# A change to a kernel

A Trainium2 kernel in raw Bass. Each change is traced through the code before it is run; then its result is given, and at the end why.

## The inputs

From the reference program:

~~~python
kernel_name = 'mk_cond_resid_d4_seqx_r8_71c83c'
~~~

The reference program's inputs, by name, type and shape:

~~~text
x: float32 [128, 32, 256]
itok_B_1_198: int32 [128]
itok_Bx257_0_4111: int32 [128, 257]
itok_B_37_3939: int32 [128]
itok_B_0_7: int32 [128]
itok_B_0_6: int32 [128]
L0_cond_weights: float32 [200, 32, 32]
L1_cond_Wq: float32 [256, 256]
L1_cond_Wk: float32 [128, 256]
L1_cond_Wv: float32 [128, 256]
L1_cond_Wo: float32 [256, 256]
L1_cond_q_norm_scale: float32 [32]
L1_cond_k_norm_scale: float32 [32]
L1_cond_k_blocks: float32 [4112, 4, 16, 32]
L1_cond_v_blocks: float32 [4112, 4, 16, 32]
L2_cond_weights: float32 [8, 32, 32]
L3_cond_W: float32 [256, 256]
L3_cond_A: float32 [8, 16, 256]
L3_cond_Bm: float32 [8, 256, 16]
L3_cond_scalings: float32 [8]
~~~

## The kernel

This version passes the check below. Parts that the changes do not touch are left out, as marked.

~~~python
import math
from contextlib import ExitStack
import concourse.bass as bass
from concourse import mybir
# ... lines 5 to 11 stand in the diff
    B, C, T = x.shape
    NBLK = table.shape[1]
    POOL_BLOCKS, G, BLOCK, HD = k_blocks.shape
    H = wq.shape[0] // HD
    HPG = H // G
    KVD = G * HD
    WINDOW = 128
    W = 11
    WP = 12
    KEYS = W * BLOCK
    GB = 8
    ROWS = GB * W
    NG = B // GB
    TB = 128 // C
    NT = B // TB
    NS = (C + BLOCK - 2) // BLOCK + 1
    NW = NS * B
    HB = BLOCK // 2
    HK = HB * W
# ... lines 31 to 36 left out
    HALF = HD // 2
# ... lines 38 to 45 left out
    w2_d = nc.dram_tensor("w2_picked", [B, C * C], f32, kind="Internal").ap()
    new_d = nc.dram_tensor("written_blocks", [NW * BLOCK, 2 * KVD], f32, kind="Internal").ap()
# ... lines 48 to 50 left out
    with ctx:
        def sb(name, shape, dt=f32):
            return ctx.enter_context(nc.sbuf_tensor(name, shape, dt))
        def sem(name):
            return ctx.enter_context(nc.semaphore(name))
        room = sb("blocks_room", [128, 4 * BLOCK * ROWS])
        turned = room[:, 0:2 * BLOCK * ROWS].rearrange("p (i f w o) -> p i f w o", i=2, o=BLOCK, w=W)
# ... lines 58 to 65 stand in the diff
        vroom = sb("v_room", [128, GB * 2 * KVD])
        vg = [half[0:HK, :].rearrange("p (f c d) -> p f c d", f=GB, c=2)
              for half in (room[:, vg_at:vg_at + GB * 2 * KVD], vroom)]
        wnat = room[:, 0:20 * 128].rearrange("p (i d) -> p i d", i=20)
        same = room[:, 20 * 128:20 * 128 + NS * NW].rearrange("p (s w) -> p s w", s=NS)
        later_at = 20 * 128 + NS * NW
        later_or_same = room[:, later_at:later_at + (2 * NS - 1) * 128].rearrange("p (s b) -> p s b", b=128)
        pick_at = later_at + (2 * NS - 1) * 128
        wpick = [room[:, pick_at:pick_at + C * C], proom[:, 0:C * C]]
        kv = room[:, vg_at:vg_at + 8 * 2 * KVD].rearrange("p (u c) -> p u c", u=8)
        x1s = [vroom[:, T * u:T * u + T] for u in range(4)]
        q1s = [vroom[:, T * u:T * u + T] for u in range(4, 8)]
        xT = [troom[:, T * i:T * i + T].rearrange("p (c t) -> p c t", c=2) for i in range(2)]
        eroom = sb("end_room", [128, 5 * NT * HALF])
# ... lines 80 to 94 stand in the diff
        part_i = sb("part_i", [128, 1], i32)
        part = sb("part", [128, 6])
        part_m = sb("part_m", [128, 6], i32)
        in_tile = sb("in_tile", [128, TB])
# ... lines 99 to 101 left out
        mask_sel = sb("mask_sel", [128, TB, 128], bf16)
        halfpow = sb("halfpow", [128, H])
        inv = sb("inv", [128, HALF])
        kvlen_i = sb("kvlen_i", [128, 1], i32)
        cond_i = sb("cond_i", [128, 1], i32)
# ... lines 107 to 125 left out
        crow = sb("crow", [128, NW])
        rowid = sb("rowid", [128, NS * BLOCK])
        off_bits = sb("off_bits", [128, 4])
        moved = sb("moved", [128, 2, NS * BLOCK])
# ... lines 130 to 135 stand in the diff
        rtmp = sb("rtmp", [128, 2, W])
        g_idx = sb("g_idx", [128, 4], i32)
        spread = sb("spread", [128, 3, 128])
        gspread = sb("gspread", [128, 2, GB, W])
        tok_idx = sb("tok_idx", [128, NT], i32)
# ... lines 141 to 143 left out
        rd_idx = sb("rd_idx", [128, 2, NG], i32)
        adiag = sb("adiag", [128, 128])
        amask = sb("amask", [128, B])
# ... lines 147 to 159 stand in the diff
        xin = [sb(f"xin{i}", [128, T]) for i in range(4)]
# ... lines 161 to 169 stand in the diff
        rrec = sb("rrec", [128, 4, HPG])
        ps = [ctx.enter_context(nc.psum_tensor(f"bank{i}", [128, 512], f32)) for i in range(8)]
        ps_s, ps_p, ps_o, ps_m = ps[0:2], [ps[2], ps[4]], ps[5], [ps[6], ps[7], ps[3]]
        s_len, s_tab, s_cond, s_subj, s_adapt = (sem(n) for n in ("len_in", "table_in", "cond_in", "subj_in", "adapt_in"))
        s_gain, s_scal = sem("gain_in"), sem("scal_in")
        s_wk, s_wq, s_wo, s_w3, s_ab = (sem(n) for n in ("wkv_in", "wq_in", "wo_in", "w3_in", "ab_in"))
        s_pick = [sem("w0_picked_in"), sem("w2_picked_in")]
        s_pickw = [sem("w0_picked_out"), sem("w2_picked_out")]
        s_bd = [sem("bd0_in"), sem("bd2_in")]
        s_xin = [sem(f"x_in{i}") for i in range(4)]
        s_q = [sem(f"q_in{i}") for i in range(2)]
        s_vst = [sem(f"values_out{i}") for i in range(2)]
        s_vin = [sem(f"values_in{i}") for i in range(2)]
        s_spill = [sem(f"x1_out{i}") for i in range(4)]
        s_x1 = [sem(f"x1_in{i}") for i in range(4)]
        s_bg = [sem(f"base_in{i}") for i in range(4)]
        s_bs = [sem(f"base_out{i}") for i in range(2)]
        s_scat = [sem(f"tokens_out{i}") for i in range(8)]
        s_gold = [sem(f"old_in{i}") for i in range(2)]
        s_gnew = [sem(f"new_in{i}") for i in range(2)]
        s_out = [sem(f"out_done{i}") for i in range(2)]
        s_cchain = sem("constant_made")
        s_dset = sem("setup_op")
        s_wrow, s_later, s_places, s_relay, s_reads = (sem(n) for n in ("wrow_ps", "later_ps", "positions_ps", "relay_ps", "reads_ps"))
        s_wt, s_wtc, s_trig, s_perm, s_w3i = (sem(n) for n in ("weights_turned", "weights_copied", "trig_ready", "base_permuted", "w3_plus_i"))
        s_zero, s_zfill, s_crow = sem("old_zeroed"), sem("second_blocks_zeroed"), sem("crow_ps")
        s_order = [sem(f"old_reordered{i}") for i in range(2)]
        s_gix = [sem("old_index_staged"), sem("new_index_staged")]
        s_look, s_passed, s_sp_passed = sem("slot_looked_up"), sem("pool_passed"), sem("sync_passed")
        s_l0, s_xtc, s_tr1, s_kvp, s_kvc, s_qc, s_x1c = (
            sem(n) for n in ("l0_done", "x1T_copied", "x1_turned", "kvq_projected", "kv_copied", "q_copied", "x1_copied"))
        s_kr, s_ms, s_rstd, s_rope = (sem(n) for n in ("k_roped", "ms_ready", "rstd_ready", "rope_op"))
# ... lines 202 to 207 stand in the diff
        block = ctx.enter_context(nc.Block())
        mark = {}
        cmark_iota, cmark_ones, cmark_bd, cmark_masks = 5, 6, 7, 10
        cmark_all = cmark_masks + 4 + HALF
# ... lines 212 to 216 left out
        FIN = {3: ("x2", 7), 0: ("x3", 8), 1: ("xa", 9), 2: ("x4", 10)}
# ... lines 218 to 232 left out
        for k in range(-8, LAST + 1):
            for step in prep_steps(k):
                bank = (served[0] + served[1]) % 2
# ... lines 236 to 245 left out
        def rope_of_pair(pair):
            return pair + {12: 1}.get(pair, 2) if isinstance(pair, int) and pair >= 12 else pair
        def rope_of_tile(tile):
            return 12 + 2 * tile if isinstance(tile, int) and tile < 2 else NT // 2 + tile
        def misc(step, it):
            bank, before = place[step]
            return bank, before + PER_LOOP[bank] * it
        def await_bank(eng, step, it):
            bank, before = misc(step, it)
            if not isinstance(before, int) or before > 0:
                eng.wait_ge(s_empty[bank], before)
        def await_step(eng, step, it):
            bank, before = misc(step, it)
            eng.wait_ge(s_full[bank], before + 1)
        def await_copied(eng, step, it):
            bank, before = misc(step, it)
            eng.wait_ge(s_empty[bank], before + 1)
        def await_keys(eng, grp, it):
            last = {place[(f"k{i}", grp)][0]: (f"k{i}", grp) for i in range(4)}
            for step in last.values():
                await_copied(eng, step, it)
        def reordered_piece(i, which, piece):
# ... lines 268 to 273 stand in the diff
            with eng.Fori(0, LOOPS) as it:
                for k in range(8, 24):
# ... lines 276 to 279 left out
        def _(dve):
            v = nc.vector
            done = [0]
            def put(ins):
                done[0] += 1
                ins.then_inc(s_dset, 1)
            def settled():
                dve.wait_ge(s_dset, done[0])
# ... lines 288 to 397 left out
            later = ps[7][:, 0:NS * (BLOCK + 1)].rearrange("p (s c) -> p s c", s=NS)
# ... lines 399 to 406 left out
            mark["owner"] = done[0]
            for s in range(NS):
                put(v.tensor_scalar(dest[:, BLOCK * s:BLOCK * s + BLOCK], later[:, s, 0:BLOCK], 0.0, DROP, ALU.is_gt, ALU.mult))
# ... lines 410 to 417 stand in the diff
            put(v.tensor_scalar(own[:, :], own[:, :], -1.0, float(BLOCK), ALU.add, ALU.mult))
            settled()
            for s in range(NS):
                put(v.tensor_scalar(rowid[:, BLOCK * s:BLOCK * s + BLOCK], iota[:, 0:BLOCK], own[:, s:s + 1], None, ALU.add))
            settled()
            put(v.tensor_tensor(dest2[:, :], dest[:, :], rowid[:, :], ALU.add))
            settled()
            src, width = dest2[:, :], NS * BLOCK
            for i, bit in enumerate((3, 2, 1, 0)):
                width -= 2 ** bit
                at = tok[:, 0, 0:C] if bit == 0 else moved[:, i % 2, 0:width]
                width = C if bit == 0 else width
                put(v.tensor_tensor(step_up[:, 0:width], src[:, 2 ** bit:2 ** bit + width], src[:, 0:width], ALU.subtract))
                settled()
                put(v.scalar_tensor_tensor(at, step_up[:, 0:width], off_bits[:, bit:bit + 1], src[:, 0:width], ALU.mult, ALU.add))
                settled()
                src = at
            for f in range(TB):
# ... lines 436 to 443 stand in the diff
            put(v.tensor_scalar(gain[:, :, :], gain[:, :, :], 1.0, None, ALU.add))
            settled()
            put(v.tensor_scalar(ngain[:, :, :], gain[:, :, :], -1.0, None, ALU.mult))
            dve.wait_ge(s_relay, 1)
# ... lines 448 to 453 stand in the diff
            def rotate(src, cos_t, sin_t, index, i, parts=(0, 1), look=None):
                outer, inner = src.shape[1:3]
                def shaped(ap):
                    return ap.rearrange("p (a h d) -> p a h d", a=outer, d=HD)
                def cut(ap, lo, hi):
                    return ap[:, :, :, lo:hi]
                def over_heads(ap, lo, hi):
                    one = ap[:, :, lo:hi].unsqueeze(2) if ap.shape[1] == outer else ap[:, :, lo:hi].unsqueeze(1)
                    return one.broadcast_to([128, outer, inner, hi - lo])
                first = ROPE * index
                if 0 in parts:
                    v.tensor_tensor(shaped(rp[:, 0, :]), src, src, ALU.mult).then_inc(s_rope, 1)
                    if look is not None:
                        look_up_half(look[0], look[1])
                    dve.wait_ge(s_rope, first + 1)
                    v.tensor_reduce(rms[:, i, 0, :], rp[:, 0, :].rearrange("p (h d) -> p h d", d=HD), AX.X, ALU.add).then_inc(s_rope, 1)
                    if look is not None:
                        look_up_half(look[0], look[1] + 1)
                    dve.wait_ge(s_rope, first + 2)
                    v.tensor_scalar(rms[:, i, 1, :], rms[:, i, 0, :], 1.0 / HD, EPS, ALU.mult, ALU.add).then_inc(s_ms, 1)
                    v.tensor_tensor(shaped(rp[:, 1, :]), src, over_heads(cos_t, 0, HD), ALU.mult).then_inc(s_rope, 1)
                if 1 in parts:
                    v.tensor_tensor(cut(shaped(rp[:, 2, :]), 0, HALF), cut(src, HALF, HD), over_heads(sin_t, 0, HALF), ALU.mult).then_inc(s_rope, 1)
                    v.tensor_tensor(cut(shaped(rp[:, 2, :]), HALF, HD), cut(src, 0, HALF), over_heads(sin_t, HALF, HD), ALU.mult).then_inc(s_rope, 1)
                    if look is not None:
                        look_up_half(look[0], look[1] + 2)
                    dve.wait_ge(s_rope, first + 5)
                    v.tensor_tensor(rp[:, 3 + i, :], rp[:, 1, :], rp[:, 2, :], ALU.add).then_inc(s_rope, 1)
            def scale_by_rstd(dst, dst_sem, index, i):
# ... lines 483 to 486 left out
                v.tensor_tensor(dst, rp[:, 3 + i, :].rearrange("p (a h d) -> p a h d", a=outer, d=HD), per_head, ALU.mult).then_inc(dst_sem, 1)
            def look_up_half(it, h):
                at = bass.ds(6 * it + h // 2, 1)
# ... lines 490 to 495 left out
                else:
                    v.scalar_tensor_tensor(hjunk[:, :], wrow[:, :], blk[:, at_blk], crow[:, :], ALU.is_equal, ALU.mult,
                                           accum_out=hits[:, at]).then_inc(s_look, 1)
            def parity_of_pair(it, p):
                return rope_of_pair(4 * it + p) % 2 if isinstance(it, int) else p % 2
            def keys_of(p):
                return kv[:, 2 * (p % 4):2 * (p % 4) + 2, 0:KVD].rearrange("p a (h d) -> p a h d", d=HD)
# ... lines 503 to 516 stand in the diff
                              n % 2 if n >= 2 else rope_of_tile(n) % 2)
            rotate_keys(0, 0)
            with dve.Fori(0, 2) as it:
# ... lines 520 to 559 left out
            mark["amask"] = done[0]
# ... lines 561 to 567 left out
            for i in range(2):
                dve.wait_ge(s_gold[i], 32)
                for piece in range(4):
# ... lines 571 to 576 stand in the diff
                v.scalar_tensor_tensor(pen[n0 % 2][:, :], keypos[:, :], tok_lo[:, bass.ds(n, 1)], pen_hi[:, :],
                                       ALU.is_le, ALU.add).then_inc(s_pen, 1)
            def slot(it, k):
                b = 16 * it + k
                if k == -8:
                    make_pen(0, 0)
                if 0 <= k < B:
# ... lines 584 to 589 stand in the diff
                        await_step(dve, (kind, n), it)
                        o = 4 * int(kind[1])
                        v.tensor_copy(kT[n % 2][:, :, :, o:o + 4].rearrange("p f w o -> p o f w"),
                                      ps_m[bank][:, 0:4 * ROWS].rearrange("p (o f w) -> p o f w", o=4, w=W)).then_inc(s_empty[bank], 1)
# ... lines 594 to 617 left out
                        v.tensor_copy(*reordered_piece(i, 0, piece)).then_inc(s_order[i], 1)
                for kind, n in fin_step(k):
                    bank, _ = misc((kind, n), it)
# ... lines 621 to 630 stand in the diff
                if 0 <= k < B:
                    dve.wait_ge(s_exp, b + 1)
                    v.reciprocal(rrec[:, k % 4, :], rsum[:, k % 4, :]).then_inc(s_rec, 1)
# ... lines 634 to 636 left out
                    for h in range(HPG):
                        last = v.tensor_scalar(pn[k % 2][:, h, :], pex[k % 2][:, h, :], rrec[:, k % 4, h:h + 1], None, ALU.mult)
                    last.then_inc(s_pn, 1)
            run_slots(dve, slot)
        @block.gpsimd
        def _(pool):
# ... lines 643 to 683 left out
            pool.wait_ge(s_dset, mark["base"])
            pool.wait_ge(s_zero, 2)
            pool.wait_ge(s_zfill, 16)
            pool.wait_ge(s_pickw[0], 16)
# ... lines 688 to 693 left out
            for r in range(2):
                at = wnat[:, 12 + 3 * r, :]
                pool.tensor_tensor(out=at, in0=at, in1=ident[:, :], op=ALU.add).then_inc(s_w3i, 1)
# ... lines 697 to 704 left out
            def pair(it, p, following):
                tile0, u0, index = 8 * it + 2 * p, 2 * p, 4 * it + p
                for u in (u0, u0 + 1):
# ... lines 708 to 710 left out
                    pool.tensor_copy(kv_idx[:, u:u + 1], tok_idx[:, bass.ds(tile0 + (u - u0), 1)]).then_inc(s_tix, 1)
# ... lines 712 to 787 left out
        def _(sp):
# ... lines 789 to 830 left out
            sp.wait_ge(s_pickw[1], 16)
            for u in range(4):
                sp.wait_ge(s_spill[u], 32 * (NT // 4))
            for i in range(2):
                sp.wait_ge(s_rope, ROPE * rope_of_tile(i) + ROPE)
                sp.dma_start(qs[i][:, :], q_d[i + 2, :, :]).then_inc(s_q[i], 16)
            for u in range(4):
                sp.dma_start(xin[u][:, :], x1_d[u, :, :]).then_inc(s_x1[u], 16)
            for f in range(TB):
                sp.dma_start(bd[C * f:C * f + C, :, C * f:C * f + C],
                             w2_d.rearrange("(n f) (c d) -> f c n d", f=TB, d=C)[f]).then_inc(s_bd[1], 16)
            def slot(it, k):
                grp = k // 8 + 1
                for n in rotated_tiles(k - 2):
                    if n + 2 < NT:
                        sp.wait_ge(s_rope, ROPE * rope_of_tile(4 * it + n) + ROPE)
# ... lines 847 to 862 left out
                for kind, n in fin_step(k):
                    if kind == "x2" and n + 4 < NT:
                        await_copied(sp, (kind, n), it)
                        sp.dma_start(xin[n % 4][:, :], x1_d[4 * it + n + 4, :, :]).then_inc(s_x1[n % 4], 16)
                    if kind == "x4":
                        await_copied(sp, (kind, n), it)
                        sp.dma_start(out_t[4 * it + n, :, :], x4s[n % 2][:, :]).then_inc(s_out[n % 2], 16)
# ... lines 870 to 873 left out
        def _(act):
# ... lines 875 to 877 left out
            for i in range(2):
                a.activation(old[i][:, :, :].rearrange("p k c -> p (k c)"), zcol[:, :].broadcast_to([128, 2 * G * BLOCK * HD]), ACT.Copy).then_inc(s_zero, 1)
# ... lines 880 to 882 left out
            act.dma_start(gain[:, 0, :], qscale.partition_broadcast(128)).then_inc(s_gain, 16)
            act.dma_start(gain[:, 1, :], kscale.partition_broadcast(128)).then_inc(s_gain, 16)
            act.dma_start(scal_col[:, :], s3.rearrange("(a u) -> a u", u=1).broadcast_to([NA, RANK])).then_inc(s_scal, 16)
            for at, w, s_w in ((4, wq, s_wq), (8, wo, s_wo), (12, w3, s_w3)):
                for r in range(2):
                    rows = w[128 * r:128 * r + 128, :]
                    if w is wo:
                        for h in range(HPG):
                            act.dma_start(wnat[:, at + 2 * r + h, :].rearrange("p (g d) -> p g d", g=G),
                                          rows.rearrange("o (g h d) -> o g h d", g=G, h=HPG)[:, :, h, :]).then_inc(s_w, 16)
                    else:
                        act.dma_start(wnat[:, at + 2 * r:at + 2 * r + 2, :], rows.rearrange(halves, c=2)).then_inc(s_w, 16)
            act.dma_start(wnat[:, 16:18, :], a3.rearrange("a r (c d) -> (a r) c d", c=2)).then_inc(s_ab, 16)
            for c in range(2):
                act.dma_start(wnat[:, 18 + c, :].rearrange("p (a r) -> p a r", a=NA),
                              b3[:, 128 * c:128 * c + 128, :].rearrange("a o r -> o a r")).then_inc(s_ab, 16)
# ... lines 899 to 905 stand in the diff
            act.wait_ge(s_trig, 1)
            a.activation(trig[:, 0, :, :], trig[:, 0, :, :], ACT.Sin, scale=0.5).then_inc(s_trig, 1)
# ... lines 908 to 910 left out
            a.activation(trig[:, 0, :, :], trig[:, 0, :, :], ACT.Copy, scale=-2.0, bias=1.0).then_inc(s_trig, 1)
            def permute_base(i, j):
                act.wait_ge(s_bg[2 * i + j], 16)
                a.activation(new[i][:, :, j, :].rearrange("p o (g d) -> p g o d", g=G),
                             old[i][:, j, :].rearrange("p (g o d) -> p g o d", g=G, o=BLOCK), ACT.Copy).then_inc(s_perm, 1)
# ... lines 916 to 918 left out
            def copy_x1T(n, u):
# ... lines 920 to 922 left out
                a.activation(xT[u % 2][:, :, :].rearrange("p c t -> p (c t)"), ps[u % 2][:, 0:T], ACT.Copy).then_inc(s_xtc, 1)
            def copy_kv_x1(n, u, turn):
                if turn is not None:
                    act.wait_ge(s_scat[u], 16 * turn)
                act.wait_ge(s_kvp, n + 1)
                a.activation(kv[:, u, :], ps[4 + u % 2][:, 0:2 * KVD], ACT.Copy).then_inc(s_kvc, 1)
                if turn is not None or u >= 4:
                    act.wait_ge(s_spill[u % 4], 32 * (2 * (0 if turn is None else turn) + u // 4))
                a.activation(x1s[u % 4][:, :], ps[2 + u % 2][:, 0:T], ACT.Copy).then_inc(s_x1c, 1)
                a.activation(q1s[u % 4][:, :], ps[4 + u % 2][:, 2 * KVD:2 * KVD + T], ACT.Copy).then_inc(s_qc, 1)
            def eight(n0, turn, last):
                for u in range(8):
                    if not (last and u == 7):
                        copy_x1T(n0 + u + 1, u + 1)
# ... lines 937 to 945 stand in the diff
            eight(0, None, False)
# ... lines 947 to 952 stand in the diff
                for piece in range(4):
                    a.activation(*reordered_piece(i, 1, piece), ACT.Copy).then_inc(s_order[i], 1)
            def slot(it, k):
                b = 16 * it + k
# ... lines 957 to 969 stand in the diff
                        await_step(act, (kind, n), it)
                        a.activation(x4s[n % 2][:, :], ps_m[bank][:, 0:T], ACT.Copy).then_inc(s_empty[bank], 1)
                if k in (0, 1):
                    for piece in (2 * k, 2 * k + 1):
# ... lines 974 to 977 left out
                        a.activation(*reordered_piece(0, 1, piece), ACT.Copy).then_inc(s_order[0], 1)
                if 0 <= k < B:
# ... lines 980 to 982 left out
                    for h in range(HPG):
                        last = a.activation(pex[k % 2][:, h, :], ps_s[k % 2][:, h * KEYS:(h + 1) * KEYS], ACT.Exp,
                                            bias=nmax[:, k % 4, h:h + 1], accum_out=rsum[:, k % 4, h:h + 1])
                    last.then_inc(s_exp, 1)
                if 0 <= k - 1 < B:
# ... lines 988 to 990 left out
                    a.activation(pT[(k - 1) % 2][:, :, :, :].rearrange("p c h t -> p (c h t)"), ps_p[(k - 1) % 2][0:HK, :],
                                 ACT.Copy).then_inc(s_ptc, 1)
                for kind, n in prep_steps(k):
                    bank, _ = misc((kind, n), it)
                    m = ps_m[bank]
                    if kind == "qT":
                        await_step(act, (kind, n), it)
                        for g in range(G):
                            rows = slice(HD * g, HD * g + HD)
                            last = a.activation(
                                qbd[n // 2 % 2][rows, TB * (n % 2):TB * (n % 2) + TB, :, C * g:C * g + C],
                                m[rows, 0:HPG * 128].rearrange("p (h f t) -> p f h t", h=HPG, f=TB), ACT.Copy, scale=SCALE)
                        last.then_inc(s_empty[bank], 1)
            run_slots(act, slot)
        @block.tensor
        def _(pe):
            mm, turn_over = nc.tensor.matmul, nc.tensor.transpose
            def turn_weights(i, bank):
                o = bank[:, :].rearrange("p (c o) -> p c o", c=2)
                for c in range(2):
                    for r in range(2):
                        dst = o[:, c, 128 * r:128 * r + 128]
                        if i == 0:
                            src = wnat[:, 2 * r + c, :]
                        elif i == 4:
                            src = wnat[:, 16 + 2 * c + r, :]
                        else:
                            src = wnat[:, 4 * i + 2 * r + c, :]
                        last = turn_over(dst, src, ident[:, :])
                last.then_inc(s_wt, 1)
            def row_in_every_partition(s_done):
                mm(ps[6][:, 0:NW], ones[:, :], diag[:, :, :].rearrange("p s b -> p (s b)"), start=True, stop=True).then_inc(s_done, 1)
            def relay(rows, bank):
                for at, i in enumerate(rows):
                    last = mm(bank[:, NT * at:NT * at + NT], spread[:, i, :], of_tile[:, :], start=True, stop=True)
                return last
            pe.wait_ge(s_cchain, cmark_ones)
            pe.wait_ge(s_dset, mark["diag"])
            row_in_every_partition(s_wrow)
            pe.wait_ge(s_dset, mark["positions"])
            relay((1, 2), ps[5]).then_inc(s_places, 1)
            pe.wait_ge(s_wk, 32)
            turn_weights(0, ps[0])
            pe.wait_ge(s_dset, mark["same"])
            for s in range(NS):
                for t in range(NS):
                    last = mm(ps[7][:, s * (BLOCK + 1):(s + 1) * (BLOCK + 1)], same[:, t, 128 * s:128 * s + 128], valid[:, t, :],
                              start=(t == 0), stop=(t == NS - 1))
# ... lines 1039 to 1050 stand in the diff
                if not isinstance(n, int) or n >= 2:
                    pe.wait_ge(s_xtc, n - 1)
                for c in range(2):
                    last = mm(ps[u % 2][:, 128 * c:128 * c + 128], xin[u % 4][:, 128 * c:128 * c + 128],
                              bd[:, bass.ds(n, 1), :].rearrange("p a b -> p (a b)"), start=True, stop=True)
                last.then_inc(s_l0, 1)
            def project(n, u):
                pe.wait_ge(s_xtc, n + 1)
                if not isinstance(n, int) or n >= 2:
# ... lines 1060 to 1062 left out
                for c in range(2):
                    last = turn_over(ps[2 + u % 2][:, 128 * c:128 * c + 128], xT[u % 2][:, c, :], ident[:, :])
                last.then_inc(s_tr1, 1)
                for c in range(2):
                    mm(ps[4 + u % 2][:, 0:2 * KVD], xT[u % 2][:, c, :], wkvT[:, c, :], start=(c == 0), stop=(c == 1))
                for c in range(2):
                    last = mm(ps[4 + u % 2][:, 2 * KVD:2 * KVD + T], xT[u % 2][:, c, :], wqT[:, c, :], start=(c == 0), stop=(c == 1))
                last.then_inc(s_kvp, 1)
            def eight(n0, turn, last):
                for u in range(8):
                    if not (last and u == 7):
                        first_stage(n0 + u + 1, (u + 1) % 8, turn + (u + 1) // 8)
                    project(n0 + u, u)
# ... lines 1076 to 1093 stand in the diff
                   start=True, stop=True)
            mm(ps[7][:, 128:128 + B], ones[:, :], adiag[:, :], start=True, stop=True).then_inc(s_reads, 1)
            eight(NT - 8, NT // 8 - 1, True)
            pe.wait_ge(s_xtc, NT)
            pe.wait_ge(s_kvc, NT)
            pe.wait_ge(s_x1c, NT)
# ... lines 1100 to 1105 stand in the diff
                if kind == "qT":
                    pe.wait_ge(s_qrd, 4 * it + n + 1)
                    await_bank(pe, (kind, n), it)
                    for h in range(HPG):
                        last = turn_over(m[:, 128 * h:128 * h + 128],
                                         qr[n % 2][:, 128 * h:128 * h + 128], ident[:, :])
                if kind[0] == "k":
# ... lines 1113 to 1116 left out
                    for o in range(4):
                        last = turn_over(m[:, ROWS * o:ROWS * o + ROWS], new[i][0:ROWS, o0 + o, 0, :], ident[0:ROWS, 0:ROWS])
                if kind == "x2":
# ... lines 1120 to 1149 stand in the diff
                        await_copied(pe, ("qT", n), it)
                        pe.wait_ge(s_pen, 4 * it + n + 1)
                    if f == 0:
# ... lines 1153 to 1155 left out
                    for h in range(HPG):
                        dst = ps_s[k % 2][:, h * KEYS:(h + 1) * KEYS]
                        mm(dst, qbd[grp % 2][:, f, h, :], kT[grp % 2][:, f, :, :].rearrange("p w o -> p (w o)"), start=True, stop=False)
                        last = mm(dst, mask_sel[:, k % 4, :], pen[n % 2][:, :], start=False, stop=True)
                    last.then_inc(s_qk, 1)
                for kind, n in fin_step(k):
                    misc_step(it, kind, n)
                if 0 <= k - 1 < B:
# ... lines 1164 to 1166 left out
                    for c in range(2):
                        for h in range(HPG):
                            last = turn_over(ps_p[(k - 1) % 2][0:HK, (HPG * c + h) * 128:(HPG * c + h + 1) * 128],
                                             pn[(k - 1) % 2][:, h, HK * c:HK * c + HK], ident[:, :])
                    last.then_inc(s_pt, 1)
                for kind, n in prep_steps(k):
                    misc_step(it, kind, n)
                if 0 <= k - 2 < B:
# ... lines 1175 to 1178 left out
                    if kb % 4 == 0 and kb >= 4:
                        pe.wait_ge(s_oc, 4 * it + kb // 4)
                    col = HPG * C * (kb % 4)
                    for c in range(2):
                        for g in range(G):
                            last = mm(ps_o[HD * g:HD * g + HD, col:col + HPG * C], vg[kb // GB % 2][:, kb % GB, c, HD * g:HD * g + HD],
                                      pT[kb % 2][:, c, :, C * g:C * g + C], start=(c == 0), stop=(c == 1))
                    last.then_inc(s_pv, 1)
# ... lines 1187 to 1208 left out
~~~

## The check

Each version is built for the chip and then run in the instruction-level simulator with its race detector on. The run must end, and the outputs must be finite and agree with the reference within bounds. A version can fail by a data race, a semaphore race, a deadlock, NaN or inf, wrong values, a read of memory that it has not written, or a refusal by the build. The simulator fills memory that was never written with NaN and refuses most reads of bytes that still belong to an earlier tile.

## Change 1, to the kernel above

~~~diff
--- before.py
+++ after.py
@@ -5,7 +5,7 @@
 def cond_resid_kernel(
     nc, x, cond, table, kvlen, subj, adapt, w0, wq, wk, wv, wo, qscale, kscale, k_blocks, v_blocks, w2, w3, a3, b3, s3, out
 ):
-    f32, bf16, i32 = mybir.dt.float32, mybir.dt.bfloat16, mybir.dt.int32
+    f32, f32r, bf16, i32 = mybir.dt.float32, mybir.dt.float32r, mybir.dt.bfloat16, mybir.dt.int32
     ALU = mybir.AluOpType
     ACT = mybir.ActivationFunctionType
     AX = mybir.AxisListType
@@ -58,8 +58,8 @@
         kT = [turned[:, i] for i in (0, 1)]
         vg_at = 2 * BLOCK * ROWS
         qs = [room[:, vg_at + GB * 2 * KVD + T * i:vg_at + GB * 2 * KVD + T * i + T] for i in range(2)]
-        proom = sb("p_room", [128, 4 * HPG * KEYS])
-        probs = proom[:, :].rearrange("p (i h k) -> p i h k", i=4, h=HPG)
+        proom = sb("key_tables_room", [128, 2 * NT * HD])
+        probs = proom[:, 0:4 * HPG * KEYS].rearrange("p (i h k) -> p i h k", i=4, h=HPG)
         pex, pn = [probs[:, i] for i in (0, 1)], [probs[:, i] for i in (2, 3)]
         troom = sb("pT_room", [128, 2 * 2 * HPG * 128])
         pT = [troom[0:HK, 512 * i:512 * i + 512].rearrange("p (c h t) -> p c h t", c=2, h=HPG) for i in range(2)]
@@ -80,15 +80,13 @@
         ang = eroom[:, 0:NT * HALF].rearrange("p (n i) -> p n i", i=HALF)
         turns = eroom[:, NT * HALF:2 * NT * HALF].rearrange("p (n i) -> p n i", i=HALF)
         trig = eroom[:, 3 * NT * HALF:5 * NT * HALF].rearrange("p (j n i) -> p j n i", j=2, i=HALF)
-        x2s, x4s = [[eroom[:, T * i:T * i + T] for i in (j, j + 1)] for j in (0, 2)]
-        x3T = [eroom[:, T * i:T * i + T].rearrange("p (c t) -> p c t", c=2) for i in (4, 5)]
-        oT = [eroom[:, T * i:T * i + T].rearrange("p (h f t) -> p h f t", h=HPG, f=TB) for i in (6, 7)]
-        xam = [eroom[:, T * 8 + 128 * i:T * 8 + 128 * i + 128] for i in range(2)]
+        x4s = [eroom[:, T * i:T * i + T] for i in range(2)]
+        qr = [eroom[:, T * i:T * i + T] for i in (2, 3)]
+        x2s, xam, pen_hi = eroom[:, 4 * T:5 * T], eroom[:, 5 * T:5 * T + 128], eroom[:, 6 * T:6 * T + KEYS]
         zcol = sb("zcol", [128, 1])
         exp_of_zero = sb("exp_of_zero", [128, 1])
         ident = sb("ident", [128, 128])
         ones = sb("ones", [128, 128])
-        iota_i = sb("iota_i", [128, NW], i32)
         iota = sb("iota", [128, NW])
         key_i = sb("key_i", [128, KEYS], i32)
         keypos = sb("keypos", [128, KEYS])
@@ -130,6 +128,7 @@
         step_up = sb("step_up", [128, NS * BLOCK])
         tok = sb("tok", [128, 4, C])
         base_idx = sb("base_idx", [128, 2], i32)
+        iota_i = crow[:, :].bitcast(i32)
         hits = sb("hits", [128, WP])
         hjunk = sb("hjunk", [128, NW])
         rd = sb("rd", [128, 2, W])
@@ -147,13 +146,16 @@
         scal_col = sb("scal_col", [128, 1])
         gain = sb("gain", [128, 2, HD])
         ngain = sb("ngain", [128, 2, HD])
-        ctab = sb("ctab", [128, 2, NT, HD])
-        stab = sb("stab", [128, 2, NT, HD])
+        ctab = [sb("query_cosines", [128, NT, HD]), proom[:, 0:NT * HD].rearrange("p (n d) -> p n d", d=HD)]
+        stab = [sb("query_sines", [128, NT, HD]), proom[:, NT * HD:].rearrange("p (n d) -> p n d", d=HD)]
         wkvT = sb("wkvT", [128, 2, 2 * KVD])
         wqT = sb("wqT", [128, 2, T])
-        woT = sb("woT", [128, HPG, T])
-        w3T = sb("w3T", [128, 2, T])
-        abT = sb("abT", [128, 2, T])
+        bT = sb("bT", [128, T])
+        woT = [sb(f"woT_{part}", [128, HPG, T], f32r) for part in ("high", "rest")]
+        w3T = [sb(f"w3T_{part}", [128, 2, T], f32r) for part in ("high", "rest")]
+        aT = [sb(f"aT_{part}", [128, T], f32r) for part in ("high", "rest")]
+        oT = [sb(f"oT_{part}", [128, HPG, TB, C], f32r) for part in ("high", "rest")]
+        x3T = [sb(f"x3T_{part}", [128, 2, 128], f32r) for part in ("high", "rest")]
         bd = sb("bd", [128, NT, 128])
         old = [sb(f"old{i}", [128, 2, G * BLOCK * HD]) for i in range(2)]
         new = [sb(f"new{i}", [128, BLOCK, 2, KVD]) for i in range(2)]
@@ -161,9 +163,7 @@
         kv_idx = sb("kv_idx", [128, 8], i32)
         rp = sb("rp", [128, 5, T])
         rms = sb("rms", [128, 2, 3, H])
-        qr = [sb(f"qr{i}", [128, T]) for i in range(2)]
         qbd = [sb(f"qbd{i}", [128, GB, HPG, 128]) for i in range(2)]
-        pen_hi = sb("pen_hi", [128, KEYS])
         pen = [sb(f"pen{i}", [128, KEYS], bf16) for i in range(2)]
         nmax = sb("nmax", [128, 4, HPG])
         rsum = sb("rsum", [128, 4, HPG])
@@ -202,6 +202,7 @@
         s_tix = sem("token_index_staged")
         s_qk, s_max, s_exp, s_rec, s_pn, s_pt, s_ptc, s_pv = (
             sem(n) for n in ("qk_done", "max_done", "exp_done", "rec_done", "p_normal", "p_turned", "pT_copied", "pv_done"))
+        s_high, s_rest, s_och, s_x3h = (sem(n) for n in ("weights_high", "weights_rest", "oT_high", "x3T_high"))
         s_oc, s_pen1, s_pen, s_qrd = (sem(n) for n in ("oT_copied", "pen_half", "pen_ready", "q_roped"))
         s_full = [sem("prep_full0"), sem("prep_full1"), sem("end_full")]
         s_empty = [sem("prep_empty0"), sem("prep_empty1"), sem("end_empty")]
@@ -268,6 +269,9 @@
             at = slice(4 * piece, 4 * piece + 4)
             return (new[i][0:ROWS, at, which, :].rearrange("p o (g d) -> p g o d", g=G),
                     old[i][0:ROWS, which, :].rearrange("p (g o d) -> p g o d", g=G, o=BLOCK)[:, :, at, :])
+        in_parts = [([w[:, :, :].rearrange("p c o -> p (c o)") for w in woT], HPG * T, ps[0]),
+                    ([w[:, :, :].rearrange("p c o -> p (c o)") for w in w3T], 2 * T, ps[1]),
+                    ([w[:, :] for w in aT], T, ps[2])]
         def run_slots(eng, slot):
             for k in range(-8, 8):
                 slot(0, k)
@@ -410,8 +414,8 @@
             dve.wait_ge(s_crow, 1)
             put(v.tensor_copy(crow[:, :], ps[6][:, 0:NW]))
             settled()
-            for s, unused in enumerate((hjunk[:, :], ctab[:, 0, 0:NW // HD, :].rearrange("p n d -> p (n d)"),
-                                        stab[:, 0, 0:NW // HD, :].rearrange("p n d -> p (n d)"))):
+            for s, unused in enumerate((hjunk[:, :], ctab[0][:, 0:NW // HD, :].rearrange("p n d -> p (n d)"),
+                                        stab[0][:, 0:NW // HD, :].rearrange("p n d -> p (n d)"))):
                 put(v.scalar_tensor_tensor(unused, wrow[:, :], blk[:, s:s + 1], crow[:, :], ALU.is_equal, ALU.mult,
                                            accum_out=own[:, s:s + 1]))
             settled()
@@ -436,8 +440,8 @@
                 put(v.tensor_scalar(spread[:, 0, C * f:C * f + C], tok[:, 0, :], in_tile[:, f:f + 1], None, ALU.mult))
             mark["spread"] = done[0]
             def tables(which):
-                for dst, of, by, lo in ((ctab[:, which, :, 0:HALF], 0, gain, 0), (ctab[:, which, :, HALF:], 0, gain, HALF),
-                                        (stab[:, which, :, 0:HALF], 1, ngain, HALF), (stab[:, which, :, HALF:], 1, gain, 0)):
+                for dst, of, by, lo in ((ctab[which][:, :, 0:HALF], 0, gain, 0), (ctab[which][:, :, HALF:], 0, gain, HALF),
+                                        (stab[which][:, :, 0:HALF], 1, ngain, HALF), (stab[which][:, :, HALF:], 1, gain, 0)):
                     put(v.tensor_tensor(dst, trig[:, of, :, :], by[:, which, lo:lo + HALF].unsqueeze(1).broadcast_to([128, NT, HALF]),
                                         ALU.mult))
             dve.wait_ge(s_gain, 32)
@@ -448,6 +452,7 @@
             put(v.tensor_copy(tok_idx[:, :], ps[6][:, 0:NT]))
             mark["tokens"] = done[0]
             dve.wait_ge(s_trig, 4)
+            dve.wait_ge(s_pickw[1], 16)
             settled()
             tables(1)
             settled()
@@ -503,14 +508,14 @@
             def rotate_keys(it, p, look=None):
                 tile0 = 8 * it + 2 * p
                 dve.wait_ge(s_kvc, tile0 + 2)
-                rotate(keys_of(p), ctab[:, 1, bass.ds(tile0, 2), :], stab[:, 1, bass.ds(tile0, 2), :], rope_of_pair(4 * it + p),
+                rotate(keys_of(p), ctab[1][:, bass.ds(tile0, 2), :], stab[1][:, bass.ds(tile0, 2), :], rope_of_pair(4 * it + p),
                        parity_of_pair(it, p), look=look)
             def scale_keys(it, p):
                 scale_by_rstd(keys_of(p), s_kr, rope_of_pair(4 * it + p), parity_of_pair(it, p))
             def rotate_queries(it, n, parts):
                 at = 4 * it + n
                 rotate(qs[n % 2][:, :].rearrange("p (g h d) -> p g h d", g=G, d=HD),
-                       ctab[:, 0, bass.ds(at, 1), :], stab[:, 0, bass.ds(at, 1), :], rope_of_tile(at),
+                       ctab[0][:, bass.ds(at, 1), :], stab[0][:, bass.ds(at, 1), :], rope_of_tile(at),
                        n % 2 if n >= 2 else rope_of_tile(n) % 2, parts)
             def scale_queries(it, n):
                 scale_by_rstd(qr[n % 2][:, :].rearrange("p (h g d) -> p g h d", g=G, d=HD), s_qrd, rope_of_tile(4 * it + n),
@@ -571,6 +576,9 @@
                     v.tensor_copy(*reordered_piece(i, 0, piece)).then_inc(s_order[i], 1)
                 if i == 0:
                     scale_keys(3, 3)
+            for i, (parts, width, bank) in enumerate(in_parts):
+                dve.wait_ge(s_high, i + 1)
+                v.tensor_tensor(parts[1], bank[:, 0:width], parts[0].bitcast(f32), ALU.subtract).then_inc(s_rest, 1)
             def make_pen(n, n0):
                 v.tensor_scalar(pen_hi[:, :], keypos[:, :], tok_hi[:, bass.ds(n, 1)], None, ALU.is_gt).then_inc(s_pen1, 1)
                 dve.wait_ge(s_pen1, n + 1)
@@ -584,6 +592,11 @@
                     dve.wait_ge(s_qk, b + 1)
                     v.tensor_reduce(nmax[:, k % 4, :], ps_s[k % 2][:, 0:HPG * KEYS].rearrange("p (h k) -> p h k", h=HPG),
                                     AX.X, ALU.max, negate=True).then_inc(s_max, 1)
+                if k % 4 == 2 and 0 <= (k - 6) // 4 < NT:
+                    dve.wait_ge(s_och, 4 * it + (k - 6) // 4 + 1)
+                    v.tensor_tensor(oT[1][:, :, :, :].rearrange("p h f t -> p f h t"),
+                                    ps_o[:, 0:TB * HPG * C].rearrange("p (f h t) -> p f h t", f=TB, h=HPG),
+                                    oT[0][:, :, :, :].rearrange("p h f t -> p f h t").bitcast(f32), ALU.subtract).then_inc(s_oc, 1)
                 for kind, n in prep_steps(k) if k < 0 else prep_steps(k - 1) if k > 0 else []:
                     bank, _ = misc((kind, n), it)
                     if kind in ("k0", "k1", "k2", "k3"):
@@ -621,10 +634,14 @@
                     if kind == "x2":
                         dve.wait_ge(s_x1[n % 4], 16 * (it + n // 4) + 16)
                         await_step(dve, (kind, n), it)
-                        v.tensor_tensor(x2s[n % 2][:, :], ps_m[bank][:, 0:T], xin[n % 4][:, :], ALU.add).then_inc(s_empty[bank], 1)
+                        v.tensor_tensor(x2s[:, :], ps_m[bank][:, 0:T], xin[n % 4][:, :], ALU.add).then_inc(s_empty[bank], 1)
+                    if kind == "x3":
+                        dve.wait_ge(s_x3h, 4 * it + n + 1)
+                        v.tensor_tensor(x3T[1][:, :, :].rearrange("p c t -> p (c t)"), ps_m[bank][:, 0:T],
+                                        x3T[0][:, :, :].rearrange("p c t -> p (c t)").bitcast(f32), ALU.subtract).then_inc(s_empty[bank], 1)
                     if kind == "xa":
                         await_step(dve, (kind, n), it)
-                        v.tensor_tensor(xam[n % 2][:, :].rearrange("p (f t) -> p f t", f=TB),
+                        v.tensor_tensor(xam[:, :].rearrange("p (f t) -> p f t", f=TB),
                                         ps_m[bank][:, 0:128].rearrange("p (f t) -> p f t", f=TB),
                                         amask[:, bass.ds(16 * it + 4 * n, TB)].unsqueeze(2).broadcast_to([128, TB, C]),
                                         ALU.mult).then_inc(s_empty[bank], 1)
@@ -899,7 +916,7 @@
             def copy_weights(i, dst, src):
                 act.wait_ge(s_wt, i + 1)
                 a.activation(dst[:, :, :].rearrange("p c o -> p (c o)"), src[:, :], ACT.Copy).then_inc(s_wtc, 1)
-            for i, dst in enumerate((wkvT, wqT, woT)):
+            for i, dst in enumerate((wkvT, wqT)):
                 copy_weights(i, dst, ps[i])
             act.wait_ge(s_dset, mark["angles"])
             a.activation(trig[:, 1, :, :], trig[:, 0, :, :], ACT.Sin).then_inc(s_trig, 1)
@@ -937,9 +954,6 @@
                     copy_kv_x1(n0 + u, u, turn)
                     if turn is None and u in BASE_AFTER:
                         permute_base(*BASE_AFTER[u])
-                    if turn is None and u == 6:
-                        copy_weights(3, w3T, ps[6])
-                        copy_weights(4, abT, ps[7])
             BASE_AFTER = {0: (0, 1), 1: (1, 0), 2: (1, 1)}
             copy_x1T(0, 0)
             permute_base(0, 0)
@@ -947,6 +961,10 @@
             with act.Fori(1, NT // 8 - 1) as it:
                 eight(8 * it, it, False)
             eight(NT - 8, NT // 8 - 1, True)
+            for i, (parts, width, bank) in enumerate(in_parts):
+                act.wait_ge(s_wt, i + 3)
+                a.activation(parts[0], bank[:, 0:width], ACT.Copy).then_inc(s_high, 1)
+            a.activation(bT[:, :], ps[2][:, T:2 * T], ACT.Copy).then_inc(s_wtc, 1)
             a.activation(exp_of_zero[:, :], zcol[:, :], ACT.Exp)
             for i in range(2):
                 act.wait_ge(s_gold[i], 32)
@@ -957,13 +975,13 @@
                 if k % 4 == 2 and 0 <= (k - 6) // 4 < NT:
                     n = (k - 6) // 4
                     act.wait_ge(s_pv, 16 * it + 4 * n + 4)
-                    a.activation(oT[n % 2][:, :, :, :].rearrange("p h f t -> p f h t"),
-                                 ps_o[:, 0:TB * HPG * C].rearrange("p (f h t) -> p f h t", f=TB, h=HPG), ACT.Copy).then_inc(s_oc, 1)
+                    a.activation(oT[0][:, :, :, :].rearrange("p h f t -> p f h t"),
+                                 ps_o[:, 0:TB * HPG * C].rearrange("p (f h t) -> p f h t", f=TB, h=HPG), ACT.Copy).then_inc(s_och, 1)
                 for kind, n in fin_step(k):
                     bank, _ = misc((kind, n), it)
                     if kind == "x3":
                         await_step(act, (kind, n), it)
-                        a.activation(x3T[n % 2][:, :, :].rearrange("p c t -> p (c t)"), ps_m[bank][:, 0:T], ACT.Copy).then_inc(s_empty[bank], 1)
+                        a.activation(x3T[0][:, :, :].rearrange("p c t -> p (c t)"), ps_m[bank][:, 0:T], ACT.Copy).then_inc(s_x3h, 1)
                     if kind == "x4":
                         if k >= 8:
                             act.wait_ge(s_out[n % 2], 16 * (2 * it + n // 2) + 16)
@@ -1039,12 +1057,10 @@
             last.then_inc(s_later, 1)
             pe.wait_ge(s_wq, 32)
             turn_weights(1, ps[1])
-            pe.wait_ge(s_wo, 64)
-            turn_weights(2, ps[2])
             pe.wait_ge(s_dset, mark["owner"])
             row_in_every_partition(s_crow)
             pe.wait_ge(s_bd[0], 16 * TB)
-            pe.wait_ge(s_wtc, 3)
+            pe.wait_ge(s_wtc, 2)
             pe.wait_ge(s_dset, mark["placed"])
             def first_stage(n, u, turn):
                 pe.wait_ge(s_xin[u % 4], 16 * (2 * turn + u // 4) + 16)
@@ -1076,18 +1092,11 @@
                     if isinstance(n0, int) and n0 == 0 and u == RELAY_AFTER:
                         pe.wait_ge(s_dset, mark["spread"])
                         relay((0,), ps[6]).then_inc(s_relay, 1)
-                    if isinstance(n0, int) and n0 == 0 and u == 5:
-                        pe.wait_ge(s_w3i, 2)
-                        pe.wait_ge(s_dset, mark["tokens"])
-                        turn_weights(3, ps[6])
-                        pe.wait_ge(s_ab, 48)
-                        turn_weights(4, ps[7])
             RELAY_AFTER = 1
             first_stage(0, 0, 0)
             eight(0, 0, False)
             with pe.Fori(1, NT // 8 - 1) as it:
                 eight(8 * it, it, False)
-            pe.wait_ge(s_wtc, 5)
             pe.wait_ge(s_dset, mark["reads"])
             for j in range(2):
                 mm(ps[7][0:ROWS, NG * j:NG * j + NG], gspread[:, j, :, :].rearrange("p f w -> p (f w)"), of_group[:, :],
@@ -1100,6 +1109,16 @@
             pe.wait_ge(s_qc, NT)
             pe.wait_ge(s_dset, mark["amask"])
             pe.wait_ge(s_cchain, cmark_qbd)
+            pe.wait_ge(s_wo, 64)
+            turn_weights(2, ps[0])
+            pe.wait_ge(s_w3i, 2)
+            turn_weights(3, ps[1])
+            pe.wait_ge(s_ab, 48)
+            turn_weights(4, ps[2])
+            def three_passes(out, left, right, start, stop):
+                for i, (l, r) in enumerate(((0, 0), (0, 1), (1, 0))):
+                    last = mm(out, left[l], right[r], start=start and i == 0, stop=stop and i == 2)
+                return last
             def misc_step(it, kind, n):
                 bank, _ = misc((kind, n), it)
                 m = ps_m[bank]
@@ -1120,30 +1139,34 @@
                     pe.wait_ge(s_oc, 4 * it + n + 1)
                     await_bank(pe, (kind, n), it)
                     for h in range(HPG):
-                        last = mm(m[:, 0:T], oT[n % 2][:, h, :, :].rearrange("p f t -> p (f t)"), woT[:, h, :],
-                                  start=(h == 0), stop=(h == HPG - 1))
+                        last = three_passes(m[:, 0:T], [part[:, h, :, :].rearrange("p f t -> p (f t)") for part in oT],
+                                            [part[:, h, :] for part in woT], h == 0, h == HPG - 1)
                 if kind == "x3":
                     if n == 0:
                         pe.wait_ge(s_bd[1], 16 * TB)
                     await_copied(pe, ("x2", n), it)
                     await_bank(pe, (kind, n), it)
                     for c in range(2):
-                        last = mm(m[:, 128 * c:128 * c + 128], x2s[n % 2][:, 128 * c:128 * c + 128],
+                        last = mm(m[:, 128 * c:128 * c + 128], x2s[:, 128 * c:128 * c + 128],
                                   bd[:, bass.ds(4 * it + n, 1), :].rearrange("p a b -> p (a b)"), start=True, stop=True)
                 if kind == "xa":
                     await_copied(pe, ("x3", n), it)
                     await_bank(pe, (kind, n), it)
                     for c in range(2):
-                        last = mm(m[:, 0:128], abT[:, 0, 128 * c:128 * c + 128], x3T[n % 2][:, c, :], start=(c == 0), stop=(c == 1))
+                        last = three_passes(m[:, 0:128], [part[:, 128 * c:128 * c + 128] for part in aT],
+                                            [part[:, c, :] for part in x3T], c == 0, c == 1)
                 if kind == "x4":
                     await_copied(pe, ("xa", n), it)
                     await_bank(pe, (kind, n), it)
                     for c in range(2):
-                        mm(m[:, 0:T], x3T[n % 2][:, c, :], w3T[:, c, :], start=(c == 0), stop=False)
-                    last = mm(m[:, 0:T], xam[n % 2][:, :], abT[:, 1, :], start=False, stop=True)
+                        three_passes(m[:, 0:T], [part[:, c, :] for part in x3T], [part[:, c, :] for part in w3T], c == 0, False)
+                    last = mm(m[:, 0:T], xam[:, :], bT[:, :], start=False, stop=True)
                 last.then_inc(s_full[bank], 1)
             def slot(it, k):
                 b = 16 * it + k
+                if k == 0:
+                    pe.wait_ge(s_rest, 3)
+                    pe.wait_ge(s_wtc, 3)
                 if 0 <= k < B:
                     grp, f, n = k // 8, k % 8, k // 4
                     if k % 4 == 0:
~~~

### Trace

**1. The hunks in order.**
- The `f32r` name is added.
- `proom` grows to `2*NT*HD` and takes the key tables.
- `eroom` is recut: `x4s`, `qr`, and single `x2s`, `xam`, `pen_hi`.
- `iota_i` becomes a view of `crow`.
- `ctab` and `stab` are split into a query half and a key half.
- Weights, `oT` and `x3T` become high/rest `f32r` pairs, single-buffered; `bT` is new.
- New semaphores are `s_high`, `s_rest`, `s_och`, `s_x3h`; `in_parts` uses banks 0, 1, 2.
- DVE waits `s_pickw[1]` before `tables(1)`, computes weight rests, and computes the rests of `oT` and `x3T`.
- ACT makes the high parts and `bT`; early weight copies 2, 3 and 4 are removed.
- PE moves weight turns 2 to 4 behind the last `eight`, uses `three_passes`, and waits `s_rest` 3 and `s_wtc` 3 at `k == 0`.

**2. Shapes and space.** `2*KVD + T` fits one 512-column bank and `128 // C` gives `TB`. The slices fit C=32, G=4, HD=32, HPG=2, T=256, B=128, NT=32, NW=384. Changes in bytes per partition: `proom` 1408 to 2048 floats, +2560. Tables −8192. Weights, `oT` and `x3T`: 1536 floats become 256+1024+1024+512+512+512 = 3840, +9216. `iota_i` −1536, `qr` −2048, `pen_hi` −704. The net is −704, so space closes.

**3. Does the `eroom` recut overlap live data?** The room has 2560 floats. `x4s` is 0:512, `qr` 512:1024, `x2s` 1024:1280, `xam` 1280:1408, `pen_hi` 1536:1712. They are disjoint. `ang` and `turns` are setup data. `pen_hi` lies on `trig[:, 0]`, whose late reader is `tables(0)`, on the DVE. `make_pen(0, 0)` comes in slot −8, after the query rotations that need those tables. The lines calling `tables(0)` are left out. Nothing printed contradicts the order.

**4. `iota_i` on `crow`.** DVE converts the integer iota after waiting for `cmark_iota`. DVE's writes of `crow` come behind its own `settled()` waits, which cover that conversion. The order holds unless left-out lines reuse `iota_i`.

**5. Key tables in `proom`.** `wpick[1]` occupies 0:1024. The new `dve.wait_ge(s_pickw[1], 16)` stands before `tables(1)`, so the outgoing DMA has finished. Could that wait hang? The issuing lines are left out, so that is undecided. Later `pex` overwrites the tables: ACT's exp needs the row maximum from DVE, and DVE issues it after all key rotations, each having waited `first + 5`. That covers the cosine and sine reads.

**6. Late weight turns, source side.** `wnat` is `room[:, 0:2560]` and `kT` is 0:2816. DVE copies into `kT` only after `await_step` on a k step, issued by PE after `turn_weights(4, ps[2])`. The Trainium skill (TensorE page) says matmuls complete in program order, so the source is read first. `kv` and `vg[0]` start at 2816. DMA waits of 64 and 48 and `s_w3i` 2 remain in front.

**7. Late weight turns, bank side.** Bank 0 is free by `s_xtc >= NT`, bank 1 likewise, bank 2 by `s_x1c >= NT`. `s_wt` goes 1, 2 early, then 3, 4, 5; ACT waits `i + 3` = 3, 4, 5. The removed `mark["tokens"]` wait protected bank 6. Its next writer is slot −8, behind the later `mark["amask"]`. Removed `s_wtc` 5 protected bank 7; its next writer waits `mark["reads"]`, past the DVE reads under `owner`. QK at k=0 writes bank 0 after `s_rest` 3 and `s_wtc` 3 (2 early plus `bT`). Banks 2 and 4 follow at k=1. No write is exposed.

**8. Do ACT and DVE meet in bank 2?** ACT raises `s_high` to 3, then issues `a.activation(bT[:, :], ps[2][:, T:2 * T], ...)`. DVE, at `s_high >= 3`, reads `bank[:, 0:width]` of bank 2. Nothing orders these two reads. The columns are disjoint and both are reads. The Trainium skill (PSUM page) says reads against reads in one bank and quadrant collide on the chip. In time: ACT needs about 0.6 µs for each 512-wide copy and 0.4 for a 256-wide one, while DVE needs about 0.7 µs for each earlier rest. DVE reaches part 2 near the end of the `bT` copy, or later if the reordering delays it. An overlap is possible, not certain. No bytes change, so values are safe in a model that tracks bytes; only a bank-level rule for reads would object.

**9. Setup deadlock?** DVE waits `s_high` 1, ACT waits `s_wt` 3, PE waits `amask`, `s_qc` and similar, all raised before these DVE waits. `scale_keys(3, 3)` also precedes them. The chain ends.

**10. `oT`, first trip.** At k=6, ACT waits `s_pv` 4 and copies bank 5, raising `s_och` to 1. DVE after its maximum waits `s_och` 1 and raises `s_oc` to 1. PE at kb=4 (k=6) waits `s_oc` 1 after issuing QK 6, which DVE needs. No cycle exists, and the two engines read bank 5 in turn. Middle trip k=10, n=1: ACT rewrites `oT[0]`. At k=8 it awaited x3 of n=0, issued after x2 of n=0, the last reader. DVE had awaited x2 itself. In the loop, n=5 gives the same distances of three slots.

**11. `x3T`, `x2s`, `xam`.** ACT writes `x3T[0]` at slot 4n+8; the readers xa and x4 stand at 4n+9 and 4n+10. The next ACT write, at 4n+12, follows its wait for x4 of n. DVE writes `x3T[1]` after `s_x3h` n+2, which ACT raises after x3 of n+1 is full, so also after x4 of n. `x2s` is rewritten after x2 of n+1 is full, behind x3 of n. `xam` is rewritten after xa of n+1, behind x4 of n. Last tile n=31 has no successor. x3 still gives exactly one `s_empty` increment, now from DVE, and xa waits for it before reusing bank 3.

**12. Legality and values.** Each subtract has one PSUM and one SBUF input. `f32r` bytes are read through `bitcast(f32)` of equal width, and the writers give `f32r` outputs. The `three_passes` outputs are fp32 at partition 0. `three_passes` sets start only on the first matmul and stop only on the last; x4 passes `False` and closes with the fp32 `xam`/`bT` matmul. High·high, high·rest and rest·high leave out only rest·rest, which is tiny. `aT` is columns 0:T and `bT` T:2T, matching i=4. The Trainium skill does not say that fp32 and fp32r may not share a group.

**13. Weighing.** Single-buffering, moved weights and aliases close. The riskiest new access is the `bT` read of bank 2 beside the DVE rest, with no semaphore between them; for bytes it closes because both only read, and PE writes the bank after `s_rest` 3 and `s_wtc` 3. A detector strict about read pairs would give B. The forecast is a pass, with that as the main doubt.

Verdict before the run: it passes the check (chance of passing: 70 in 100).

### Result

The version failed with a data race.

~~~text
PsumBankConflict: PSUM bank conflict (core 0): DVE READ(bank2) and the earlier Activation READ(bank2) both use PSUM bank 2, partitions 0-31, and nothing orders them: the earlier instruction is Activation instruction #163 and engine DVE is only synchronized with Activation instructions through #162.
Prior Instruction I-3090 : ACT Activation out=[dt.float32@bT_set:[[256, 128], [1, 256]]] in=[dt.float32@bank2_set+256:[[512, 128], [1, 256]], 0, 1, 0] func=ActivationFunctionType.Copy  update:S[weights_copied]++1
Current Instruction I-738 : DVE TensorTensor wait:S[weights_high]>=3 out=[dt.float32r@aT_rest_set:[[256, 128], [1, 256]]] in=[dt.float32@bank2_set:[[512, 128], [1, 256]], dt.float32@aT_high_set:[[256, 128], [1, 256]]] op=AluOpType.subtract  update:S[weights_rest]++1
~~~

## Trying a fix

Step 8 found this pair: DVE I-738, held only by `s_high` 3 (Activation #162), reads bank 2 beside Activation #163, I-3090, the `bT` copy. Step 13 wrongly weighed bytes alone. DVE must wait for that copy's own increment, `s_wtc` 3, before its third rest.

~~~diff
--- before.py
+++ after.py
@@ -579,4 +579,6 @@
             for i, (parts, width, bank) in enumerate(in_parts):
                 dve.wait_ge(s_high, i + 1)
+                if i == 2:
+                    dve.wait_ge(s_wtc, 3)
                 v.tensor_tensor(parts[1], bank[:, 0:width], parts[0].bitcast(f32), ALU.subtract).then_inc(s_rest, 1)
             def make_pen(n, n0):
~~~

`s_wtc` counts `wkvT`, `wqT` and `bT`, so 3 puts the third DVE rest behind the last Activation read of bank 2. Activation reaches that copy on `s_wt` 5 alone, without waiting for a rest, so no cycle arises. The printed `oT` and `x3T` rests already wait for the other reader. No space changes. What remains is a later fault, hidden so far, in the main slots or in left-out lines. Chance of passing: 83 in 100.

The patched version passed the check.

The pass confirms the pair as the fault and the wait as its cure; the patched version was not run on a chip. Only the overlap of `bT` copy and third rest goes. Two wordings fail: "weighed bytes alone", since step 13 adds "A detector strict about read pairs would give B", and "last Activation read of bank 2", since `ps_p[0]`, read in the later slots, is bank 2 too.

## Why change 1 failed

The rule is the check's and the Trainium skill's (PSUM page): two engines' accesses to one bank and quadrant need an order, reads and disjoint columns included. Before the change, ACT alone copied each turned weight out. On a chip, the page measured ScalarE and VectorE reads so overlapping as `PSUM_COLLISION`, with mostly wrong data; whether these two overlap was not run.

The trace in hindsight. Step 8 had the pair and the page's rule, then set them aside with "No bytes change, so values are safe in a model that tracks bytes". Step 13 named the strict detector but kept a pass as the likelier outcome. With a race detector in the check and the page counting reads against reads, a report was the likelier one. The estimate of overlap in time was beside the point for the check, since the detector asks for an ordering.

Step 2 holds on a recount: +2560 − 8192 + 9216 − 1536 − 2048 − 704 = −704. Step 7 has a smaller slip: "Banks 2 and 4 follow at k=1" is true of bank 2 only. `ps_p[(k - 1) % 2]` is bank 2 at k=1 and bank 4 at k=2, so bank 4 comes one slot later and the order that step 7 relies on is unharmed. The patched version keeps the late turns as they were.

Step 3 also says too much: `make_pen(0, 0)` does not come after all the query rotations that need the tables, since SP's slots still wait for rotations under `for n in rotated_tiles(k - 2):`. What `pen_hi` needs is only that `tables(0)` has read `trig` before, and the line that calls it is left out.

To carry over. When a second engine begins to access a PSUM bank on a semaphore, check that every later instruction of the first engine on that bank and quadrant, even a read of other columns, is ordered against that access: put it before the increment, let the second engine wait for its own increment, or hold it until the second engine's access is done.
